# A change to a kernel

A Trainium2 kernel in raw Bass. Each change is traced through the code before it is run; then its result is given, and at the end why.

## The inputs

From the reference program:

~~~python
kernel_name = 'mk_lm_tower_d1_tok_ids1024_r4_835627'
~~~

The reference program's inputs, by name, type and shape:

~~~text
x: int32 [4, 512]
L0_tok_weight: float32 [256, 50257]
L0_tok_bias: float32 [256]
L0_attn_Wq: float32 [256, 128]
L0_attn_Wk: float32 [256, 128]
L0_attn_Wv: float32 [256, 256]
L0_attn_Wgk1: float32 [256, 16]
L0_attn_Wgk2: float32 [16, 128]
L0_attn_bgk2: float32 [128]
L0_attn_Wg: float32 [256, 256]
L0_attn_gnw: float32 [16]
L0_attn_Wo: float32 [256, 256]
L0_ffn_wq: float32 [256, 256]
L0_ffn_wk: float32 [256, 256]
L0_ffn_wv: float32 [256, 256]
L0_ffn_wo: float32 [256, 256]
L0_ffn_w_router: float32 [256, 8]
L0_ffn_wg: float32 [8, 256, 704]
L0_ffn_wu: float32 [8, 256, 704]
L0_ffn_wd: float32 [8, 704, 256]
L0_ffn_g1: float32 [256]
L0_ffn_g2: float32 [256]
~~~

## The kernel

This version passes the check below. Parts that the changes do not touch are left out, as marked.

~~~python
from contextlib import ExitStack
import numpy as np
import concourse.bass as bass
from concourse import mybir
ALU = mybir.AluOpType
ACT = mybir.ActivationFunctionType
AX = mybir.AxisListType
F32 = mybir.dt.float32
F16 = mybir.dt.float16
I32 = mybir.dt.int32
P = 128
B, T, D = 4, 512, 256
KC = D // P
TT = T // P
NT = B * TT
H = 16
# ... lines 17 to 21 left out
UH, U = 8, B * H // 8
VW = UH * (HD + 1) + 32 - (HD + 1)
ST = 64
X, HID, TOP = 8, 704, 2
# ... lines 26 to 82 left out
    def take(self, *shape, dtype=F32):
        n = int(np.prod(shape))
        words = n if dtype != F16 else n // 2
        assert self.at + words <= self.words, (self.at, words, self.words)
        ap = self.tensor[:, self.at:self.at + words]
        self.at += words
        if dtype != F32:
            ap = ap.bitcast(dtype)
        if len(shape) > 1:
            names = "abcd"[:len(shape)]
            ap = ap.rearrange(f"p ({' '.join(names)}) -> p {' '.join(names)}",
                              **{k: v for k, v in zip(names, shape)})
        return ap
# ... lines 96 to 110 left out
    def __init__(self, eng, sem, base=0):
        self.eng, self.sem, self.base, self.n = eng, sem, base, 0
    def after(self, ins):
        self.n += 1
        ins.then_inc(self.sem, 1)
        self.eng.wait_ge(self.sem, self.base + self.n)
def linear_attention(nc, ctx, s):
    ar = Arena(s.scratch, s.scratch_words)
    xn = ar.take(TT, D)
# ... lines 120 to 143 left out
    mv = ar.take(TT, 2)
    rstd = ar.take(TT)
    ps, c = s.psum, s.const
    oT = lambda k: ps[:, 4 + k, :]
    v_of = lambda t: vz[:, t, :, 0:4:3, :]
    names = ["h", "mv", "rstd", "xn", "xTp", "xT", "z1p", "z1", "gkp", "qp", "kp", "vp", "v", "gp", "th", "sg", "zb",
             "lsig", "ls", "dout", "exps", "kst", "qx", "ksTp", "ksT", "ap", "att", "used", "sp", "sadd", "oT", "sq",
             "msp", "ln", "rinv", "og", "yp", "dve", "act", "pool"]
    sem = {n: ctx.enter_context(nc.semaphore("gla_" + n)) for n in names}
    block = ctx.enter_context(nc.Block())
    @block.gpsimd
    def _(eng):
# ... lines 156 to 163 left out
        for b in range(B):
            eng.wait_ge(sem["mv"], b + 1)
            if b:
                eng.wait_ge(sem["xn"], b * TT)
            o.after(eng.tensor_scalar(rstd, mv[:, :, 1], 1e-5, None, ALU.add))
            eng.tensor_tensor(rstd, rstd, c("powers")[:, 0:TT], ALU.pow).then_inc(sem["rstd"], 1)
    @block.scalar
    def _(eng):
        eng.wait_ge(s.const_in, 48)
        o = Order(eng, sem["act"])
        def x_and_low_rank(b):
            for k in range(KC):
                eng.wait_ge(sem["xTp"], b * KC + k + 1)
                eng.activation(xT[:, k, :], ps[:, k, :], ACT.Copy).then_inc(sem["xT"], 1)
            eng.wait_ge(sem["z1p"], b + 1)
            eng.activation(z1T[0:LOW, :], ps[0:LOW, 6, :], ACT.Copy).then_inc(sem["z1"], 1)
        def decays(b):
            eng.wait_ge(sem["zb"], b + 1)
            o.after(eng.activation(e1, zb, ACT.Abs))
            o.after(eng.activation(e1, e1, ACT.Exp, scale=-1.0))
            eng.activation(e1, e1, ACT.Ln, bias=1.0).then_inc(sem["lsig"], 1)
            for t in range(TT):
                eng.wait_ge(sem["vp"], b * 2 + t // 2 + 1)
                eng.activation(v_of(t), ps[:, t // 2, t % 2 * D:(t % 2 + 1) * D].rearrange(
                    "p (a j d) -> p a j d", j=2, d=DV), ACT.Copy).then_inc(sem["v"], 1)
            eng.wait_ge(sem["ls"], b + 1)
            eng.activation(e_in, ls, ACT.Exp, scale=1.0 / 16).then_inc(sem["exps"], 1)
            eng.activation(e_inv, ls, ACT.Exp, scale=-1.0 / 16).then_inc(sem["exps"], 1)
            eng.wait_ge(sem["dout"], b + 1)
            eng.activation(e_out, e_out, ACT.Exp, scale=1.0 / 16).then_inc(sem["exps"], 1)
            eng.wait_ge(sem["ksTp"], b + 1)
            eng.activation(ksT, ps[:, 0, :].rearrange("p (t n) -> p t n", t=TT), ACT.Copy).then_inc(sem["ksT"], 1)
            for k in range(KC):
# ... lines 197 to 201 left out
                eng.activation(th, ps[:, 6 + k, :], ACT.Tanh, scale=0.5).then_inc(sem["th"], 1)
        def one_over_rms(b):
            for k in range(KC):
                eng.wait_ge(sem["msp"], b * KC + k + 1)
                eng.activation(ogT[:, k, :], ps[:, 2 + k, :], ACT.Ln, bias=c("eps")).then_inc(sem["ln"], 1)
            for k in range(KC):
                eng.wait_ge(sem["ln"], b * KC + k + 1)
                eng.activation(ogT[:, k, :], ogT[:, k, :], ACT.Exp, scale=-0.5).then_inc(sem["rinv"], 1)
        x_and_low_rank(0)
        for b in range(B):
            decays(b)
            for k in range(KC):
                eng.wait_ge(sem["oT"], b + 1)
                if b:
                    eng.wait_ge(sem["yp"], b * 2)
                eng.activation(ogT[:, k, :], oT(k), ACT.Square).then_inc(sem["sq"], 1)
            if b + 1 < B:
# ... lines 219 to 221 left out
    def _(eng):
        eng.wait_ge(s.const_in, 48)
        def transposes(b):
            for k in range(KC):
                for t in range(TT):
                    if k == 0:
                        eng.wait_ge(sem["xn"], b * TT + t + 1)
                    m = eng.transpose(ps[:, k, t * P:(t + 1) * P], xn[:, t, k * P:(k + 1) * P], c("ident"))
                m.then_inc(sem["xTp"], 1)
        def project(bank, w, n, name):
            for k in range(KC):
                m = eng.matmul(ps[0:n, bank, :], w[:, k, :], xT[:, k, :], start=k == 0, stop=k == KC - 1)
            m.then_inc(sem[name], 1)
        def gate_projections(b):
            eng.wait_ge(s.gla_w_in, s.gla_w_n)
            eng.wait_ge(sem["xT"], (b + 1) * KC)
            project(6, s.wgk1, LOW, "z1p")
        def projections(b):
# ... lines 240 to 243 left out
            project(2, s.gwq, P, "qp")
            project(3, s.gwk, P, "kp")
# ... lines 246 to 251 left out
            project(6, s.wvg[:, :, D:D + P], P, "gp")
            eng.wait_ge(sem["zb"], b + 1)
            project(7, s.wvg[:, :, D + P:2 * D], P, "gp")
        def chunks(b):
            eng.wait_ge(sem["v"], (b + 1) * TT)
            eng.wait_ge(sem["kst"], b + 1)
            for t in range(TT):
                m = eng.transpose(ps[:, 0, t * P:(t + 1) * P], ks[:, t, :], c("ident"))
# ... lines 260 to 297 left out
            m.then_inc(sem["oT"], 1)
# ... lines 299 to 314 left out
        for b in range(B):
            chunks(b)
            eng.wait_ge(sem["att"], (b + 1) * TT * G)
            if b + 1 < B:
                transposes(b + 1)
            mean_squares(b)
            if b + 1 < B:
# ... lines 322 to 325 left out
    def _(eng):
# ... lines 327 to 331 left out
        def moments(b):
            hb = s.h[:, b * TT:(b + 1) * TT, :]
            eng.wait_ge(s.rows_in[b], 16 * TT)
            o.after(eng.tensor_tensor(hb, hb, spread(s.tok_bias, 1, TT), ALU.add))
# ... lines 336 to 339 left out
            for t in range(TT):
                m = eng.bn_aggr(mv[:, t, :], stats[:, t, :])
# ... lines 342 to 345 left out
            m.then_inc(sem["mv"], 1)
        def layernorm(b):
            eng.wait_ge(sem["mv"], b + 1)
# ... lines 349 to 351 left out
            for t in range(TT):
                eng.tensor_scalar(xn[:, t, :], s.h[:, b * TT + t, :], mv[:, t, 0:1], rstd[:, t:t + 1],
                                  ALU.subtract, ALU.mult).then_inc(sem["xn"], 1)
        def gate_bias(b):
            eng.wait_ge(sem["gkp"], b + 1)
            eng.tensor_scalar(zb, ps[:, 7, :], s.bgk2, None, ALU.add).then_inc(sem["zb"], 1)
        def queries_and_keys(b):
# ... lines 359 to 361 left out
            eng.tensor_tensor_scan(ls, c("subreset"), zb, 0.0, ALU.mult, ALU.add).then_inc(sem["ls"], 1)
# ... lines 363 to 370 left out
            o.after(eng.scalar_tensor_tensor(qd, ps[:, 2, :].rearrange("p (t n) -> p t n", n=P), DK ** -0.5, ei,
                                             ALU.mult, ALU.mult))
# ... lines 373 to 375 left out
            o.after(eng.tensor_tensor(ka[:, :, lo], kp[:, :, lo], ev[:, :, lo], ALU.mult))
            o.after(eng.tensor_tensor(kb[:, :, hi], kp[:, :, hi], ev[:, :, hi], ALU.mult))
            eng.wait_ge(sem["exps"], (b + 1) * 3)
            o.after(eng.tensor_tensor(kb[:, :, lo], kp[:, :, lo], eo[:, :, lo], ALU.mult))
            o.after(eng.tensor_tensor(ks[:, :, hi], kp[:, :, hi], eo[:, :, hi], ALU.mult))
            eng.tensor_tensor(ks[:, :, lo], kb[:, :, lo], ei[:, :, P - 1:P].broadcast_to([P, TT, SUB]),
                              ALU.mult).then_inc(sem["kst"], 1)
            eng.wait_ge(sem["kst"], b + 1)
            for j in range(HPG):
                m = eng.tensor_scalar(qx[:, j, :, :], qd, c("headmask")[:, j:j + 1], None, ALU.mult)
# ... lines 386 to 389 left out
            o.after(eng.tensor_tensor(qi[:, :, hi], qd[:, :, hi], ei[:, :, SUB - 1:SUB].broadcast_to([P, TT, SUB]),
                                      ALU.mult))
            o.after(eng.tensor_tensor(dec.unsqueeze(2), ei[:, :, SUB - 1:SUB], ei[:, :, P - 1:P], ALU.mult))
        def gate(b):
            for k in range(KC):
                eng.wait_ge(sem["th"], b * KC + k + 1)
                eng.scalar_tensor_tensor(sg[:, k, :], th, 1.0, ps[:, 6 + k, :], ALU.add, ALU.mult)\
                   .then_inc(sem["sg"], 1)
                eng.wait_ge(sem["sg"], b * KC + k + 1)
        def chunks(b):
            for t in range(TT):
                for g in range(G):
# ... lines 402 to 405 left out
                    eng.tensor_tensor(att[:, g, :, :], ps[:, g, :].rearrange("p (j n) -> p j n", j=HPG),
                                      spread(c("upto"), 1, HPG), ALU.mult).then_inc(sem["att"], 1)
                    if g == 1 and t < TT - 1:
                        eng.wait_ge(sem["sp"], b * (TT - 1) + t + 1)
                        own = dstate if t else state[:, 1, :]
                        m = eng.tensor_tensor(own, ps[:, 7, 0:D], c("headblock"), ALU.mult)
                        if t:
                            o.after(m)
                            m = eng.scalar_tensor_tensor(state[:, (t + 1) % 2, :], state[:, t % 2, :],
                                                         dec[:, t:t + 1], dstate, ALU.mult, ALU.add)
                        m.then_inc(sem["sadd"], 1)
                        eng.wait_ge(sem["sadd"], b * (TT - 1) + t + 1)
                if b + 1 < B and t == 1:
                    moments(b + 1)
                if b + 1 < B and t == 2:
                    layernorm(b + 1)
        def normalise(b):
            for k in range(KC):
                eng.wait_ge(sem["rinv"], b * KC + k + 1)
                o.after(eng.scalar_tensor_tensor(ogT[:, k, :], oT(k), s.gnw_half, ogT[:, k, :], ALU.mult, ALU.mult))
                eng.tensor_tensor(ogT[:, k, :], ogT[:, k, :], sg[:, k, :], ALU.mult).then_inc(sem["og"], 1)
        def add_outputs(b):
            for i in range(2):
                eng.wait_ge(sem["yp"], b * 2 + i + 1)
                hh = s.h[:, b * TT + 2 * i:b * TT + 2 * i + 2, :]
                eng.tensor_tensor(hh, hh, ps[:, 4 + i, :].rearrange("p (t d) -> p t d", t=2),
                                  ALU.add).then_inc(sem["h"], 1)
# ... lines 433 to 435 left out
        for b in range(B):
            queries_and_keys(b)
            gate(b)
            if b:
                add_outputs(b - 1)
            chunks(b)
            if b + 1 < B:
                gate_bias(b + 1)
            normalise(b)
# ... lines 445 to 451 stand in the diff
    nT = oT
    qk = ar.take(2, 2 * UH * HD)
    rot = ar.take(2 * UH * HD)
    sq = ar.take(TT, UH, ST, dtype=F16)
    sk = ar.take(TT, UH, ST, dtype=F16)
    qT = ar.take(2, UH // 2, T, dtype=F16)
# ... lines 458 to 464 left out
    stats, mv, rn = ar.take(TT, 6), ar.take(B, TT, 2), ar.take(B, 2, TT)
    ssq, r2 = ar.take(TT), ar.take(TT)
    junk = ar.take(D)
    stage = ar.take(2, HID)
    ps, c = s.psum, s.const
    OUT, TAIL, MAXB, STK = 3, 4, 5, 7
    at = {0: 0, 1: 4, 3: 7, 2: 8}
    names = ["mv", "rn", "n1", "n1Tp", "n1T", "pj", "va", "qkr", "rope", "hi", "stk", "sTp", "stT", "mp", "mx",
             "neg", "s2Tp", "q2T", "pp", "exp", "pv", "oq", "oqTp", "on", "oTp", "oT", "yp", "x", "g", "ssq", "r2",
             "n2", "nTp", "nT", "lp", "lg", "split", "w0", "w1", "dve", "act", "pool"]
    sem = {n: ctx.enter_context(nc.semaphore("att_" + n)) for n in names}
    block = ctx.enter_context(nc.Block())
    has_next = lambda u: u + 1 < U
    new_sequence = lambda u: u >= 0 and u % 2 == 0 and u // 2 + 1 < B
    closing = lambda u: u >= 2 and u % 2 == 0
    routing_turn = lambda u: u >= 3 and u % 2
# ... lines 481 to 492 stand in the diff
            if n >= 2:
                eng.wait_ge(sem["split"], n - 1)
            eng.dma_start(stage[:, n % 2, :], s.wgu_dram[n % 2][n // 2]).then_inc(sem[f"w{n % 2}"], 16)
# ... lines 496 to 514 stand in the diff
            if u >= 2:
                eng.wait_ge(sem["pv"], (u - 1) * UH)
            hv = lambda a: a.rearrange("p (h d) -> p h d", d=HD)
            eng.activation(vh[:, u % 2, t, :, 0:HD], hv(ps[:, MAXB + t % 2, 2 * UH * HD:3 * UH * HD]), ACT.Copy)\
               .then_inc(sem["va"], 1)
            eng.wait_ge(sem["rope"], n + 1)
            if u:
                eng.wait_ge(sem["s2Tp"], u * 2)
            two = lambda a: a.rearrange("p h (j d) -> p h j d", d=HD)
            q, k = hv(qk[:, t % 2, 0:UH * HD]), hv(qk[:, t % 2, UH * HD:2 * UH * HD])
            eng.activation(two(sq[:, t, :, 0:2 * HD]), spread(q, 2, 2), ACT.Copy, scale=HD ** -0.5)\
               .then_inc(sem["hi"], 1)
            eng.activation(two(sk[:, t, :, 0:3 * HD])[:, :, 0:3:2, :], spread(k, 2, 2), ACT.Copy)\
               .then_inc(sem["hi"], 1)
        def stacks_out(u, t):
            eng.wait_ge(sem["sTp"], u * TT + t + 1)
# ... lines 531 to 538 stand in the diff
        def exponentials(u, h):
            n = u * UH + h
            eng.wait_ge(sem["pp"], n + 1)
            if n >= 2:
                eng.wait_ge(sem["pv"], n - 1)
            src = ps[:, 0:3, :].rearrange("p a n -> p (a n)")[:, 0:10 * P]
            eng.activation(pT[:, n % 2, :], src, ACT.Exp).then_inc(sem["exp"], 1)
        def quad_out(quad):
# ... lines 547 to 549 left out
            eng.activation(oq, ps[:, OUT, :], ACT.Copy).then_inc(sem["oq"], 1)
        def tail_out(name, b, k):
            eng.wait_ge(sem[name + "p"], b * KC + k + 1)
            if name == "oT" and b:
                eng.wait_ge(sem["lp"], b)
            if name == "nT":
                eng.wait_ge(sem["yp"], (b + 1) * 2)
            eng.activation(oT[:, k, :], ps[:, TAIL, :], ACT.Copy).then_inc(sem[name], 1)
# ... lines 558 to 607 stand in the diff
        for k in range(KC):
            tail_out("oT", B - 1, k)
        squares(B - 1)
        for k in range(KC):
            tail_out("nT", B - 1, k)
# ... lines 613 to 626 stand in the diff
                eng.wait_ge(sem["n1T"], (u // 2 + 1) * KC)
                if u:
                    eng.wait_ge(sem["mx"], u * TT * UH)
            if t >= 2:
                eng.wait_ge(sem["va"], n - 1)
            w = s.wqkv.rearrange("p k (j g n) -> p k j g n", j=3, g=2)
            for k in range(KC):
                m = eng.matmul(ps[:, MAXB + t % 2, 0:3 * UH * HD], n1T[:, k, t * P:(t + 1) * P],
                               w[:, k, :, u % 2, :], start=k == 0, stop=k == KC - 1)
            m.then_inc(sem["pj"], 1)
        def stack_up(u, t):
            n = u * TT + t
            eng.wait_ge(sem["stk"], n + 1)
            if t:
                eng.wait_ge(sem["stT"], 2 * n)
            for i, stack in enumerate((sq, sk)):
                for a in range(UH // 2):
                    at_word = (i * UH // 2 + a) * P // 2
                    m = eng.transpose(ps[:, STK, at_word:at_word + P // 2].bitcast(F16),
                                      stack[:, t, 2 * a:2 * a + 2, :].rearrange("p h d -> p (h d)"), s.ident16)
            m.then_inc(sem["sTp"], 1)
        def max_scores(u, t, hs):
            eng.wait_ge(sem["stT"], 2 * (u * TT + t + 1))
            for h in hs:
                n = (u * TT + t) * UH + h
                if t == 0 and h < 2:
                    eng.wait_ge(sem["va"], (u + 1) * TT)
                else:
                    eng.wait_ge(sem["mx"], n - 1)
                rows, bank = slice(h % 2 * ST, (h % 2 + 1) * ST), MAXB + n % 2
                eng.matmul(ps[:, bank, 0:(t + 1) * P], qT[rows, u % 2, h // 2, t * P:(t + 1) * P],
# ... lines 658 to 668 stand in the diff
                                      sq[:, t, 2 * a:2 * a + 2, :].rearrange("p h d -> p (h d)"), s.ident16)
                if t % 2:
                    m.then_inc(sem["s2Tp"], 1)
        def scores(u, h):
            n = u * UH + h
# ... lines 674 to 694 left out
        def queries_back(quad):
            eng.wait_ge(sem["oq"], quad + 1)
            if quad:
                eng.wait_ge(sem["on"], quad)
            for t in range(TT):
                m = eng.transpose(ps[:, TAIL, t * P:(t + 1) * P], oq[:, t * P:(t + 1) * P], c("ident"))
            m.then_inc(sem["oqTp"], 1)
        def heads_up(b, k):
            eng.wait_ge(sem["on"], 4 * (b + 1))
            if k:
                eng.wait_ge(sem["oT"], b * KC + k)
            for t in range(TT):
                m = eng.transpose(ps[:, TAIL, t * P:(t + 1) * P], heads[:, t, k * P:(k + 1) * P], c("ident"))
            m.then_inc(sem["oTp"], 1)
        def output_projection(b, i):
            eng.wait_ge(sem["oT"], (b + 1) * KC)
            for t in (2 * i, 2 * i + 1):
                for k in range(KC):
                    m = eng.matmul(ps[:, TAIL, (t % 2) * D:(t % 2 + 1) * D], oT[:, k, t * P:(t + 1) * P],
                                   s.wo[:, k, :], start=k == 0, stop=k == KC - 1)
            m.then_inc(sem["yp"], 1)
        def n2_up(b, k):
            eng.wait_ge(sem["n2"], (b + 1) * TT)
            if k:
                eng.wait_ge(sem["nT"], b * KC + k)
            for t in range(TT):
                m = eng.transpose(ps[:, TAIL, t * P:(t + 1) * P], s.n2[:, b * TT + t, k * P:(k + 1) * P], c("ident"))
            m.then_inc(sem["nTp"], 1)
        def router(b):
            eng.wait_ge(sem["nT"], (b + 1) * KC)
            for t in range(TT):
                for k in range(KC):
                    m = eng.matmul(ps[:, TAIL, t * X:(t + 1) * X], nT[:, k, t * P:(t + 1) * P], s.wr[:, k, :],
                                   start=k == 0, stop=k == KC - 1)
            m.then_inc(sem["lp"], 1)
        def turn(u):
            last = (u - 3) // 2
            def step(h):
                if u >= 0:
                    if h < UH - 1:
                        scores(u, h + 1)
                    weighted_values(u, h)
            if has_next(u):
                project(u + 1, 0)
                project(u + 1, 1)
            if u >= 0:
                eng.wait_ge(sem["q2T"], (u + 1) * TT)
                scores(u, 0)
# ... lines 743 to 798 stand in the diff
        for i in range(2):
            if i:
                eng.wait_ge(sem["g"], (B - 1) * 2 + 1)
            output_projection(B - 1, i)
        eng.wait_ge(sem["g"], B * 2)
        for k in range(KC):
            n2_up(B - 1, k)
        router(B - 1)
    @block.vector
    def _(eng):
# ... lines 809 to 812 left out
        def moments(b):
# ... lines 814 to 817 left out
            for t in range(TT):
                m = eng.bn_aggr(mv[:, b, t, :], stats[:, t, :])
                if t < TT - 1:
                    m.then_inc(sem["dve"], 1)
            o.n += TT - 1
# ... lines 823 to 832 stand in the diff
            if n >= 2:
                eng.wait_ge(sem["hi"], 2 * (n - 1))
            qkp = v3(ps[:, MAXB + t % 2, 0:2 * UH * HD])
            cos, sin = (c(name)[:, t * HD:(t + 1) * HD] for name in ("cos", "sin"))
            o.after(eng.tensor_tensor(v3(qk[:, t % 2]), qkp, spread(cos, 1, 2 * UH), ALU.mult))
            o.after(eng.tensor_tensor(v3(rot)[:, :, 0:half], qkp[:, :, half:HD], spread(sin[:, 0:half], 1, 2 * UH),
                                      ALU.mult))
            eng.tensor_tensor(v3(rot)[:, :, half:HD], qkp[:, :, 0:half], spread(sin[:, half:HD], 1, 2 * UH),
                              ALU.mult).then_inc(sem["qkr"], 1)
            eng.wait_ge(sem["qkr"], n + 1)
            eng.tensor_tensor(qk[:, t % 2], qk[:, t % 2], rot, ALU.add).then_inc(sem["rope"], 1)
            eng.wait_ge(sem["rope"], n + 1)
        def low_halves(u, t):
# ... lines 846 to 848 left out
            o.after(eng.scalar_tensor_tensor(sq[:, t, :, 2 * HD:3 * HD], v3(qk[:, t % 2, 0:UH * HD]), HD ** -0.5,
                                             sq[:, t, :, 0:HD], ALU.mult, ALU.subtract))
# ... lines 851 to 853 left out
        def maxima(u, t, hs):
            for h in hs:
                n = (u * TT + t) * UH + h
                eng.wait_ge(sem["mp"], n + 1)
                eng.tensor_reduce(mx[:, t, h:h + 1], ps[:, MAXB + n % 2, 0:(t + 1) * P], AX.X, ALU.max)\
                   .then_inc(sem["mx"], 1)
            if hs[-1] == UH - 1:
                eng.wait_ge(sem["mx"], n + 1)
                eng.wait_ge(sem["sTp"], (u + 1) * TT)
                eng.tensor_scalar(sq[:, t, :, 3 * HD:3 * HD + 1], mx[:, t, :].unsqueeze(2), -1.0, None, ALU.mult)\
                   .then_inc(sem["neg"], 1)
                eng.wait_ge(sem["neg"], u * TT + t + 1)
        def divided(quad):
            eng.wait_ge(sem["oqTp"], quad + 1)
            out = ps[:, TAIL, :].rearrange("p (t h d) -> p t h d", t=TT, h=4)
            o.after(eng.reciprocal(rden.unsqueeze(3), out[:, :, :, HD:HD + 1]))
            if quad >= 4:
                eng.wait_ge(sem["oTp"], quad // 4 * KC)
            q = quad % 4
# ... lines 873 to 896 stand in the diff
            eng.wait_ge(sem["lp"], b + 1)
            eng.tensor_copy(s.logits[:, b * TT:(b + 1) * TT, :],
                            ps[:, TAIL, 0:TT * X].rearrange("p (t x) -> p t x", t=TT)).then_inc(sem["lg"], 1)
        def turn(u):
            if has_next(u):
                rotate(u + 1, 0)
                rotate(u + 1, 1)
            if u >= 1:
# ... lines 905 to 927 stand in the diff
            if has_next(u):
                maxima(u + 1, 2, range(UH))
            if closing(u):
# ... lines 931 to 943 stand in the diff
            if k < KC - 1:
                o.after(m)
        m.then_inc(s.att_w_in, 1)
        o.after(eng.memset(sq[:, :, :, 3 * HD:ST], 0.0))
        o.after(eng.memset(sk[:, :, :, 3 * HD:ST], 0.0))
        o.after(eng.memset(sk[:, :, :, 3 * HD:3 * HD + 1], 1.0))
# ... lines 950 to 961 stand in the diff
        logits(B - 1)
def routing(nc, ctx, s):
    ar = Arena(s.scratch, s.scratch_words)
    ar.at = s.wd_words
    stage = ar.take(DQ, DC, D)
    tx = lambda: ar.take(NT, X)
    eq, one1, one2, lg2, both, pref, tot = (tx() for _ in range(7))
    m1, m2, pick, w1s, w2s = (ar.take(NT) for _ in range(5))
    incl, excl, tot_e = ar.take(X, NT), ar.take(X, NT), ar.take(X, NT)
    n_t, end_t = ar.take(X), ar.take(X)
    slot = ar.take(2, NT)
    cmp_t, own = ar.take(XT, X), ar.take(XT)
    tiles_i = ar.tensor[:, ar.at:ar.at + X].bitcast(I32)
    ps, c = s.psum, s.const
    names = ["both", "cnt", "slots", "e", "we", "dve", "pad", "wd0", "wd1", "wd2", "hi", "lo"]
    sem = {n: ctx.enter_context(nc.semaphore("route_" + n)) for n in names}
    block = ctx.enter_context(nc.Block())
    @block.vector
    def _(eng):
        o = Order(eng, sem["dve"])
        eng.memset(stage[HC[-1][1]:P, DQ - 1, DC - 1, :], 0.0).then_inc(sem["pad"], 1)
        def first_of_the_largest(values, top, onehot):
            o.after(eng.tensor_reduce(top, values, AX.X, ALU.max))
            o.after(eng.tensor_tensor(eq, values, spread(top, 2, X), ALU.is_equal))
            o.after(eng.tensor_tensor(eq, eq, spread(c("rank8"), 1, NT), ALU.mult))
            o.after(eng.tensor_reduce(pick, eq, AX.X, ALU.max))
            o.after(eng.tensor_tensor(onehot, eq, spread(pick, 2, X), ALU.is_equal))
        lg = s.logits[:, :, :]
        first_of_the_largest(lg, m1, one1)
        o.after(eng.scalar_tensor_tensor(lg2, one1, -3e38, lg, ALU.mult, ALU.add))
        first_of_the_largest(lg2, m2, one2)
        eng.tensor_tensor(both, one1, one2, ALU.add).then_inc(sem["both"], 1)
        eng.tensor_tensor(w2s, m2, m1, ALU.subtract).then_inc(sem["e"], 1)
        eng.wait_ge(sem["we"], 1)
        o.after(eng.tensor_scalar(w1s, w2s, 1.0, None, ALU.add))
        o.after(eng.reciprocal(s.w[:, 0, :], w1s))
        o.after(eng.tensor_tensor(s.w[:, 1, :], w2s, s.w[:, 0, :], ALU.mult))
        eng.wait_ge(sem["cnt"], 1)
        o.after(eng.tensor_copy(pref, ps[:, 0, 0:NT * X].rearrange("p (t e) -> p t e", e=X)))
        o.after(eng.tensor_copy(tot_e, ps[:, 1, 0:NT * X].rearrange("p (t e) -> p e t", e=X)))
        o.after(eng.tensor_tensor_scan(incl.rearrange("p e t -> p (e t)"), c("ereset"),
                                       tot_e.rearrange("p e t -> p (e t)"), 0.0, ALU.mult, ALU.add))
        o.after(eng.tensor_tensor(excl, incl, tot_e, ALU.subtract))
        o.after(eng.tensor_scalar(tiles_i, incl[:, :, NT - 1], P - 1.0, None, ALU.add))
        o.after(eng.tensor_scalar(tiles_i, tiles_i, 7, None, ALU.arith_shift_right))
        o.after(eng.tensor_copy(n_t, tiles_i))
        o.after(eng.tensor_tensor_scan(end_t, c("ones")[:, 0:X], n_t, 0.0, ALU.mult, ALU.add))
        o.after(eng.tensor_tensor(cmp_t, spread(end_t, 1, XT), spread(c("tileno"), 2, X), ALU.is_le))
        o.after(eng.tensor_reduce(own, cmp_t, AX.X, ALU.add))
        o.after(eng.tensor_scalar(s.expert[:, :], own, X - 1.0, None, ALU.min))
        o.after(eng.tensor_tensor(n_t, end_t, n_t, ALU.subtract))
        o.after(eng.tensor_scalar(n_t, n_t, float(P), None, ALU.mult))
        o.after(eng.tensor_tensor(excl, excl, spread(n_t, 2, NT), ALU.add))
        o.after(eng.tensor_tensor(pref, pref, excl.rearrange("p e t -> p t e"), ALU.add))
        for i, onehot in enumerate((one1, one2)):
            o.after(eng.tensor_tensor(lg2, onehot, pref, ALU.mult))
            o.after(eng.tensor_reduce(slot[:, i, :], lg2, AX.X, ALU.add))
        eng.tensor_copy(s.slots[:, :, :], slot).then_inc(sem["slots"], 1)
        for n in range(X * DQ):
            eng.wait_ge(sem["hi"], n + 1)
            eng.scalar_tensor_tensor(s.wd[:, n * DC:(n + 1) * DC, 1, :], stage[:, n % DQ, :, :], W_SCALE,
                                     s.wd[:, n * DC:(n + 1) * DC, 0, :], ALU.mult, ALU.subtract).then_inc(sem["lo"], 1)
    @block.scalar
    def _(eng):
        eng.wait_ge(sem["e"], 1)
        eng.activation(w2s, w2s, ACT.Exp).then_inc(sem["we"], 1)
        for n in range(X * DQ):
            eng.wait_ge(sem[f"wd{n % DQ}"], 16 * DC * (n // DQ + 1))
            eng.activation(s.wd[:, n * DC:(n + 1) * DC, 0, :], stage[:, n % DQ, :, :], ACT.Copy, scale=W_SCALE)\
               .then_inc(sem["hi"], 1)
    @block.tensor
    def _(eng):
        eng.wait_ge(sem["both"], 1)
        rhs = both.rearrange("p t e -> p (t e)")
        eng.matmul(ps[:, 0, 0:NT * X], c("before"), rhs, start=True, stop=True)
        eng.matmul(ps[:, 1, 0:NT * X], c("ones"), rhs, start=True, stop=True).then_inc(sem["cnt"], 1)
    @block.sync
    def _(eng):
        eng.wait_ge(sem["pad"], 1)
        for n in range(X * DQ):
# ... lines 1042 to 1048 left out
    def _(eng):
        eng.wait_ge(s.rows_zeroed, 16)
        eng.wait_ge(sem["slots"], 1)
        for t in range(NT):
            for i in range(TOP):
                eng.indirect_dma_start(
                    out=s.rows, out_offset=bass.IndirectOffsetOnAxis(ap=s.slots[:, i, t:t + 1], axis=0),
                    in_=s.n2[:, t, :], in_offset=None).then_inc(s.rows_out, 16)
        eng.wait_ge(s.rows_out, 16 * NT * TOP)
def experts(nc, ctx, s):
    ar = Arena(s.scratch, s.scratch_words)
    ar.at = s.wd_words
# ... lines 1061 to 1067 left out
    ps, c = s.psum, s.const
    names = ["x0", "x1", "xTp", "xTh", "xT", "gp", "sil", "hid", "hTp", "hTh", "lo4", "hT", "yp", "y", "out0", "out1"]
    sem = {n: ctx.enter_context(nc.semaphore("exp_" + n)) for n in names}
    block = ctx.enter_context(nc.Block())
    rows = lambda dram, j: dram[bass.ds(j * P, P), :]
    def turns(tile, eng):
# ... lines 1074 to 1079 left out
        for j in range(2 * pairs + 3, XT):
            tile(j, j % 2, (j + 1) // 2 + 1, last=j == XT - 1)
    @block.sync
    def _(eng):
        for r in range(2):
            eng.dma_start(xin[:, r, :], rows(s.rows, r)).then_inc(sem[f"x{r}"], 16)
        def tile(j, r, nth, first=False, last=False):
# ... lines 1087 to 1095 left out
    def _(eng):
        def load(r, nth):
            eng.wait_ge(sem[f"x{r}"], 16 * nth)
            for k in range(KC):
                m = eng.transpose(ps[:, 6, k * P:(k + 1) * P], xin[:, r, k * P:(k + 1) * P], c("ident"))
            m.then_inc(sem["xTp"], 1)
        def down(j, e, first=False):
# ... lines 1103 to 1106 left out
            for q, (_, size) in enumerate(HC):
# ... lines 1108 to 1113 left out
        def expert(j):
            return eng.value_load(s.expert[0:1, bass.ds(j, 1)], min_val=0, max_val=X - 1)
        def tile(j, r, nth, first=False, last=False):
# ... lines 1117 to 1132 left out
            if not last:
# ... lines 1134 to 1137 left out
            for q, (h0, n) in enumerate(HC):
                m = eng.transpose(ps[0:n, 4 + q // 4, (q % 4) * P:(q % 4 + 1) * P], hid[:, r, h0:h0 + n], c("ident"))
            m.then_inc(sem["hTp"], 1)
            if last:
# ... lines 1142 to 1147 left out
    def _(eng):
        def x_high(j, r):
            eng.wait_ge(sem["xTp"], j + 1)
            eng.activation(xT[:, r, 0, :, :], ps[:, 6, 0:D].rearrange("p (k n) -> p k n", k=KC), ACT.Copy)\
               .then_inc(sem["xTh"], 1)
        def tile(j, r, nth, first=False, last=False):
            if first:
                x_high(0, 0)
            for u in range(2):
                eng.wait_ge(sem["gp"], 2 * j + u + 1)
                eng.activation(hid[:, r, u * HH:(u + 1) * HH], ps[:, 2 * u, 0:HH], ACT.Silu, scale=1 / W_SCALE)\
                   .then_inc(sem["sil"], 1)
            if not last:
# ... lines 1161 to 1164 left out
            eng.activation(hT[:, 0, 0:full, :], chunk(full), ACT.Copy).then_inc(sem["hTh"], 1)
            eng.activation(hT[0:rest, 0, full, :], chunk(full + 1)[0:rest, full, :], ACT.Copy).then_inc(sem["hTh"], 1)
        turns(tile, eng)
    @block.vector
    def _(eng):
# ... lines 1170 to 1173 left out
        def result(j, r, stored):
# ... lines 1175 to 1177 left out
            eng.tensor_scalar(y[:, r, :], ps[:, 7, 0:D], 1 / W_SCALE, None, ALU.mult).then_inc(sem["y"], 1)
        def tile(j, r, nth, first=False, last=False):
            if first:
                x_low(0, 0)
            for u in range(2):
                eng.wait_ge(sem["sil"], 2 * j + u + 1)
                half = hid[:, r, u * HH:(u + 1) * HH]
                eng.scalar_tensor_tensor(half, ps[:, 2 * u + 1, 0:HH], 1 / W_SCALE, half, ALU.mult, ALU.mult)\
                   .then_inc(sem["hid"], 1)
            if not last:
# ... lines 1188 to 1195 left out
            if last:
                result(j, r, j // 2)
        turns(tile, eng)
def combine(nc, ctx, s, out):
    ar = Arena(s.scratch, s.scratch_words)
    got = ar.take(NT * TOP, D)
    names = ["y"]
    sem = {n: ctx.enter_context(nc.semaphore("comb_" + n)) for n in names}
    back = [ctx.enter_context(nc.semaphore(f"comb_back{i}")) for i in range(NT)]
    done = ctx.enter_context(nc.semaphore("comb_done"))
# ... lines 1206 to 1208 left out
    def _(eng):
# ... lines 1210 to 1215 left out
    def _(eng):
        for t in range(NT):
            eng.wait_ge(back[t], 16 * TOP)
            for i in range(TOP):
                m = eng.scalar_tensor_tensor(s.h[:, t, :], got[:, t * TOP + i, :], s.w[:, i, t:t + 1], s.h[:, t, :],
                                             ALU.mult, ALU.add)
# ... lines 1222 to 1224 left out
    def _(eng):
        for t in range(0, NT, 2):
            eng.wait_ge(sem["y"], (t + 2) * TOP)
            eng.dma_start(out_t[:, t:t + 2, :], s.h[:, t:t + 2, :]).then_inc(done, 16)
        eng.wait_ge(done, 16 * NT // 2)
class Shared:
    pass
def build(nc, a, out):
    s = Shared()
    with ExitStack() as ctx:
        sb = lambda name, shape, dt=F32: ctx.enter_context(nc.sbuf_tensor(name, shape, dt))
        sem = lambda name: ctx.enter_context(nc.semaphore(name))
        s.psum = ctx.enter_context(nc.psum_tensor("psum", [P, 8, 512], F32))
# ... lines 1238 to 1240 left out
        s.junk = sb("junk", [P, 4])
# ... lines 1242 to 1252 left out
        s.n2 = sb("n2", [P, NT, D])
        w3 = lambda name, n: sb(name, [P, KC, n])
        early = Arena(s.n2[:, :, :].rearrange("p t d -> p (t d)"), NT * D)
# ... lines 1256 to 1267 left out
        s.rows_out, s.rows_zeroed = sem("rows_out"), sem("rows_zeroed")
# ... lines 1269 to 1274 left out
        s.rows_in = [sem(f"rows_in{b}") for b in range(B)]
        s.gla_w_n, s.vec_n = 16 * 7, 16 * 3 + 1
        s.logits = sb("logits", [P, NT, X])
        s.wqkv, s.wo, s.wr = w3("wqkv", 3 * D), w3("wo", D), w3("wr", X)
        s.g1_t = sb("g1", [P, KC]); s.g1 = s.g1_t[:, :]
        s.g2_t = sb("g2", [P, D]); s.g2 = s.g2_t[:, :]
# ... lines 1281 to 1284 left out
        with block:
            @block.sync
            def _(eng):
# ... lines 1288 to 1304 left out
                eng.dma_start(s.g2, a["g2"].partition_broadcast(P)).then_inc(s.att_w_in, 16)
# ... lines 1306 to 1308 left out
                eng.dma_start(s.rows.rearrange("(j p) d -> p j d", p=P), spread(zero, 1, XT)).then_inc(s.rows_zeroed, 16)
            @block.vector
            def _(eng):
# ... lines 1312 to 1314 left out
                eng.tensor_scalar(s.gnw_half, s.gnw_half, 0.5, None, ALU.mult).then_inc(s.vec_in, 1)
# ... lines 1316 to 1353 left out
~~~

## The check

Each version is built for the chip and then run in the instruction-level simulator with its race detector on. The run must end, and the outputs must be finite and agree with the reference within bounds. A version can fail by a data race, a semaphore race, a deadlock, NaN or inf, wrong values, a read of memory that it has not written, or a refusal by the build. The simulator fills memory that was never written with NaN and refuses most reads of bytes that still belong to an earlier tile.

## Change 1, to the kernel above

~~~diff
--- before.py
+++ after.py
@@ -445,7 +445,7 @@
         add_outputs(B - 1)
 def softmax_attention(nc, ctx, s):
     ar = Arena(s.scratch, s.scratch_words)
-    xn = ar.take(TT, D)
+    x = ar.take(TT, D)
     heads = ar.take(TT, D)
     n1T = ar.take(KC, T)
     oT = ar.take(KC, T)
@@ -481,12 +481,38 @@
     @block.gpsimd
     def _(eng):
         o = Order(eng, sem["pool"])
-        for n in range(2 * X * KC):
+        def split(n):
             eng.wait_ge(sem[f"w{n % 2}"], 16 * (n // 2 + 1))
             w, w16 = stage[:, n % 2, :], (s.wg, s.wu)[n % 2]
             o.after(eng.tensor_scalar(w, w, W_SCALE, None, ALU.mult))
             o.after(eng.tensor_copy(w16[:, n // 2, 0, :], w))
             eng.tensor_tensor(w16[:, n // 2, 1, :], w, w16[:, n // 2, 0, :], ALU.subtract).then_inc(sem["split"], 1)
+        def norm_factors(b):
+            eng.wait_ge(sem["mv"], b + 1)
+            eng.tensor_scalar(rn[:, b, 0, :], mv[:, b, :, 1], 1e-5, None, ALU.add).then_inc(sem["pool"], 1)
+            eng.tensor_scalar(rn[:, b, 1, :], mv[:, b, :, 1], 1.0 + 1e-6, 1e-11, ALU.mult, ALU.add)\
+               .then_inc(sem["pool"], 1)
+            o.n += 2
+            eng.wait_ge(sem["pool"], o.n)
+            r = rn[:, b].rearrange("p a t -> p (a t)")
+            eng.tensor_tensor(r, r, c("powers")[:, 0:2 * TT], ALU.pow).then_inc(sem["rn"], 1)
+        def rms_factors(b):
+            eng.wait_ge(sem["ssq"], (b + 1) * TT)
+            o.after(eng.tensor_scalar(r2, ssq, 1.0 / D, 1e-6, ALU.mult, ALU.add))
+            eng.tensor_tensor(r2, r2, c("powers")[:, 0:TT], ALU.pow).then_inc(sem["r2"], 1)
+        chunks = iter(range(2 * X * KC))
+        def splits(n):
+            for _ in range(n):
+                split(next(chunks))
+        norm_factors(0)
+        for u in range(-1, U):
+            splits(1 if u in (-1, U - 1) else 2)
+            if new_sequence(u):
+                norm_factors(u // 2 + 1)
+            splits(1 if u in (-1, U - 1) else 2)
+            if closing(u):
+                rms_factors(u // 2 - 1)
+        rms_factors(B - 1)
     @block.sync
     def _(eng):
         for n in range(2 * X * KC):
@@ -496,19 +522,9 @@
     @block.scalar
     def _(eng):
         o = Order(eng, sem["act"])
-        def norm_factors(b):
-            eng.wait_ge(sem["mv"], b + 1)
-            eng.activation(rn[:, b, 0, :], mv[:, b, :, 1], ACT.Ln, bias=c("eps")).then_inc(sem["act"], 1)
-            eng.activation(rn[:, b, 1, :], mv[:, b, :, 1], ACT.Ln, scale=1.0 + 1e-6, bias=c("eps11"))\
-               .then_inc(sem["act"], 1)
-            o.n += 2
-            eng.wait_ge(sem["act"], o.n)
-            r = rn[:, b].rearrange("p a t -> p (a t)")
-            eng.activation(r, r, ACT.Exp, scale=-0.5).then_inc(sem["rn"], 1)
-        def n1_out(b):
-            for k in range(KC):
-                eng.wait_ge(sem["n1Tp"], b * KC + k + 1)
-                eng.activation(n1T[:, k, :], ps[:, (STK, TAIL)[k], :], ACT.Copy).then_inc(sem["n1T"], 1)
+        def n1_out(b, k):
+            eng.wait_ge(sem["n1Tp"], b * KC + k + 1)
+            eng.activation(n1T[:, k, :], ps[:, STK, :], ACT.Copy).then_inc(sem["n1T"], 1)
         def v_and_high(u, t):
             n = u * TT + t
             eng.wait_ge(sem["qkr"], n + 1)
@@ -531,8 +547,8 @@
             both = ps[:, STK, :].bitcast(F16).rearrange("p (s a n) -> p s a n", s=2, n=P)
             for i, dst in enumerate((qT, kT)):
                 eng.activation(dst[:, u % 2, :, t * P:(t + 1) * P], both[:, i], ACT.Copy).then_inc(sem["stT"], 1)
-        def shifted_q_out(u):
-            for t in range(TT):
+        def shifted_q_out(u, ts):
+            for t in ts:
                 eng.wait_ge(sem["s2Tp"], u * 2 + t // 2 + 1)
                 two = ps[:, (STK, TAIL)[t // 2], :].bitcast(F16).rearrange("p (s a n) -> p s a n", s=2, n=P)
                 eng.activation(qT[:, u % 2, :, t * P:(t + 1) * P], two[:, t % 2], ACT.Copy).then_inc(sem["q2T"], 1)
@@ -558,50 +574,55 @@
         def squares(b):
             eng.wait_ge(sem["g"], (b + 1) * 2)
             for t in range(TT):
-                eng.activation(junk, xn[:, t, :], ACT.Square, accum_out=ssq[:, t:t + 1]).then_inc(sem["ssq"], 1)
+                eng.activation(junk, x[:, t, :], ACT.Square, accum_out=ssq[:, t:t + 1]).then_inc(sem["ssq"], 1)
                 eng.wait_ge(sem["ssq"], b * TT + t + 1)
-            o.after(eng.activation(r2, ssq, ACT.Ln, scale=1.0 / D, bias=c("eps6")))
-            eng.activation(r2, r2, ACT.Exp, scale=-0.5).then_inc(sem["r2"], 1)
         def turn(u):
             def step(h):
                 if u >= 0:
                     exponentials(u, h)
-            if has_next(u):
-                v_and_high(u + 1, 0)
             step(0)
             if u >= 1:
                 quad_out(2 * u - 1)
             if has_next(u):
+                v_and_high(u + 1, 0)
                 v_and_high(u + 1, 1)
-            for h in (1, 2):
-                step(h)
-                if has_next(u):
-                    stacks_out(u + 1, h - 1)
-                    v_and_high(u + 1, h + 1)
-                if closing(u):
-                    tail_out("oT", u // 2 - 1, h - 1)
-                if routing_turn(u):
-                    tail_out("nT", (u - 3) // 2, h - 1)
-            if new_sequence(u):
-                norm_factors(u // 2 + 1)
+            step(1)
+            if has_next(u):
+                stacks_out(u + 1, 0)
+            if closing(u):
+                tail_out("oT", u // 2 - 1, 0)
+            step(2)
+            if has_next(u):
+                stacks_out(u + 1, 1)
+                v_and_high(u + 1, 2)
+                v_and_high(u + 1, 3)
+            if closing(u):
+                tail_out("oT", u // 2 - 1, 1)
+            if routing_turn(u):
+                tail_out("nT", (u - 3) // 2, 0)
             step(3)
             if has_next(u):
                 stacks_out(u + 1, 2)
-                stacks_out(u + 1, 3)
+            if routing_turn(u):
+                tail_out("nT", (u - 3) // 2, 1)
             step(4)
             if u >= 0:
                 quad_out(2 * u)
+            if has_next(u):
+                stacks_out(u + 1, 3)
             step(5)
+            if new_sequence(u):
+                n1_out(u // 2 + 1, 0)
             step(6)
+            if new_sequence(u):
+                n1_out(u // 2 + 1, 1)
             if closing(u):
                 squares(u // 2 - 1)
             step(7)
             if has_next(u):
-                shifted_q_out(u + 1)
-            if new_sequence(u):
-                n1_out(u // 2 + 1)
-        norm_factors(0)
-        n1_out(0)
+                shifted_q_out(u + 1, range(TT))
+        for k in range(KC):
+            n1_out(0, k)
         for u in range(-1, U):
             turn(u)
         quad_out(2 * U - 1)
@@ -613,14 +634,15 @@
     @block.tensor
     def _(eng):
         eng.wait_ge(s.att_w_in, s.att_w_n)
-        def n1_transposes(b):
+        def n1_up(b, k):
             eng.wait_ge(sem["n1"], (b + 1) * TT)
-            if b:
-                eng.wait_ge(sem["q2T"], (2 * b) * TT)
-            for k in range(KC):
-                for t in range(TT):
-                    m = eng.transpose(ps[:, (STK, TAIL)[k], t * P:(t + 1) * P], xn[:, t, k * P:(k + 1) * P], c("ident"))
-                m.then_inc(sem["n1Tp"], 1)
+            if k:
+                eng.wait_ge(sem["n1T"], b * KC + k)
+            elif b:
+                eng.wait_ge(sem["stT"], 2 * (2 * b) * TT)
+            for t in range(TT):
+                m = eng.transpose(ps[:, STK, t * P:(t + 1) * P], s.n2[:, b * TT + t, k * P:(k + 1) * P], c("ident"))
+            m.then_inc(sem["n1Tp"], 1)
         def project(u, t):
             n = u * TT + t
             if t == 0:
@@ -658,11 +680,12 @@
                            kT[rows, u % 2, h // 2, 0:(t + 1) * P], start=True, stop=True)
                 eng.matmul(ps[:, bank, t * P:(t + 1) * P], s.ident16, s.future_k,
                            start=False, stop=True, skip_group_check=True).then_inc(sem["mp"], 1)
-        def shifted_q(u):
-            for t in range(TT):
+        def shifted_q(u, ts):
+            for t in ts:
                 eng.wait_ge(sem["neg"], u * TT + t + 1)
                 if t == 0:
                     eng.wait_ge(sem["stT"], 2 * (u + 1) * TT)
+                    eng.wait_ge(sem["n1T"], min((u + 1) // 2 + 1, B) * KC)
                 for a in range(UH // 2):
                     at_word = (t % 2 * UH // 2 + a) * P // 2
                     m = eng.transpose(ps[:, (STK, TAIL)[t // 2], at_word:at_word + P // 2].bitcast(F16),
@@ -743,56 +766,71 @@
             step(0)
             if u >= 1:
                 queries_back(2 * u - 1)
-            for h in (1, 2):
-                step(h)
-                if closing(u):
-                    heads_up(u // 2 - 1, h - 1)
-                if routing_turn(u):
-                    eng.wait_ge(sem["on"], 2 * u)
-                    n2_up(last, h - 1)
-                if has_next(u):
-                    stack_up(u + 1, h - 1)
-                    project(u + 1, h + 1)
+            step(1)
+            if closing(u):
+                heads_up(u // 2 - 1, 0)
+            if has_next(u):
+                stack_up(u + 1, 0)
+                project(u + 1, 2)
+                project(u + 1, 3)
+            step(2)
+            if closing(u):
+                heads_up(u // 2 - 1, 1)
+            if routing_turn(u):
+                eng.wait_ge(sem["on"], 2 * u)
+                n2_up(last, 0)
+            if has_next(u):
+                stack_up(u + 1, 1)
             step(3)
             if closing(u):
                 output_projection(u // 2 - 1, 0)
             if routing_turn(u):
-                router(last)
+                n2_up(last, 1)
             if has_next(u):
                 stack_up(u + 1, 2)
-                stack_up(u + 1, 3)
                 max_scores(u + 1, 0, range(UH))
             step(4)
             if u >= 0:
                 if closing(u):
                     eng.wait_ge(sem["g"], (u // 2 - 1) * 2 + 1)
                 if routing_turn(u):
-                    eng.wait_ge(sem["lg"], last + 1)
+                    eng.wait_ge(sem["nT"], (last + 1) * KC)
                 queries_back(2 * u)
             if has_next(u):
+                stack_up(u + 1, 3)
                 max_scores(u + 1, 1, range(UH))
             step(5)
             if closing(u):
                 eng.wait_ge(sem["on"], 2 * u + 1)
                 output_projection(u // 2 - 1, 1)
+            if routing_turn(u):
+                eng.wait_ge(sem["on"], 2 * u + 1)
+                router(last)
+            if new_sequence(u):
+                n1_up(u // 2 + 1, 0)
             if has_next(u):
                 max_scores(u + 1, 2, range(UH))
             step(6)
+            if new_sequence(u):
+                n1_up(u // 2 + 1, 1)
             if has_next(u):
                 max_scores(u + 1, 3, range(UH // 2))
             step(7)
             if has_next(u):
+                shifted_q(u + 1, (0, 1))
                 max_scores(u + 1, 3, range(UH // 2, UH))
                 if u >= 0:
                     eng.wait_ge(sem["on"], 2 * u + 1)
                 if closing(u):
                     eng.wait_ge(sem["g"], (u // 2) * 2)
-                shifted_q(u + 1)
-            if new_sequence(u):
-                n1_transposes(u // 2 + 1)
-        n1_transposes(0)
+                if routing_turn(u):
+                    eng.wait_ge(sem["lg"], last + 1)
+                shifted_q(u + 1, (2, 3))
+        for k in range(KC):
+            n1_up(0, k)
         for u in range(-1, U):
             turn(u)
+        eng.wait_ge(sem["lg"], B - 1)
         queries_back(2 * U - 1)
         for k in range(KC):
             heads_up(B - 1, k)
@@ -823,10 +861,13 @@
             m.then_inc(sem["mv"], 1)
             eng.wait_ge(sem["mv"], b + 1)
             eng.wait_ge(sem["dve"], o.n)
-        def normalised(b, factor, done):
-            for t in range(TT):
-                eng.tensor_scalar(xn[:, t, :], s.h[:, b * TT + t, :], mv[:, b, t, 0:1], rn[:, b, factor, t:t + 1],
+        def normalised(b, factor, out, done):
+            for t in range(TT):
+                eng.tensor_scalar(out[:, t, :], s.h[:, b * TT + t, :], mv[:, b, t, 0:1], rn[:, b, factor, t:t + 1],
                                   ALU.subtract, ALU.mult).then_inc(sem[done], 1)
+        def rmsnormed(b):
+            eng.wait_ge(sem["rn"], b + 1)
+            normalised(b, 1, s.n2[:, b * TT:(b + 1) * TT, :], "n1")
         def rotate(u, t):
             n = u * TT + t
             eng.wait_ge(sem["pj"], n + 1)
@@ -873,24 +914,22 @@
             hq = heads[:, :, q * 4 * HD:(q + 1) * 4 * HD].rearrange("p t (h d) -> p t h d", h=4)
             eng.tensor_tensor(hq, out[:, :, :, 0:HD], spread(rden, 3, HD), ALU.mult).then_inc(sem["on"], 1)
             eng.wait_ge(sem["on"], quad + 1)
-        def layernorm_again(b):
-            nonlocal_n1 = min(b + 2, B) * KC
-            eng.wait_ge(sem["n1Tp"], nonlocal_n1)
-            normalised(b, 0, "x")
+        def layernormed(b):
+            eng.wait_ge(sem["ssq"], b * TT)
+            normalised(b, 0, x, "x")
         def add_attention(b, i):
             eng.wait_ge(sem["yp"], b * 2 + i + 1)
             eng.wait_ge(sem["x"], (b + 1) * TT)
-            x2 = xn[:, 2 * i:2 * i + 2, :]
+            x2 = x[:, 2 * i:2 * i + 2, :]
             eng.tensor_tensor(x2, x2, ps[:, TAIL, :].rearrange("p (t d) -> p t d", t=2), ALU.add)\
                .then_inc(sem["g"], 1)
             eng.wait_ge(sem["g"], b * 2 + i + 1)
         def n2_and_h(b):
             hb = s.h[:, b * TT:(b + 1) * TT, :]
-            o.after(eng.tensor_tensor(hb, hb, xn, ALU.add))
+            o.after(eng.tensor_tensor(hb, hb, x, ALU.add))
             eng.wait_ge(sem["r2"], b + 1)
-            eng.wait_ge(s.rows_zeroed, 16)
-            for t in range(TT):
-                eng.scalar_tensor_tensor(s.n2[:, b * TT + t, :], xn[:, t, :], r2[:, t:t + 1], s.g2,
+            for t in range(TT):
+                eng.scalar_tensor_tensor(s.n2[:, b * TT + t, :], x[:, t, :], r2[:, t:t + 1], s.g2,
                                          ALU.mult, ALU.mult).then_inc(sem["n2"], 1)
             eng.wait_ge(sem["n2"], (b + 1) * TT)
         def logits(b):
@@ -905,23 +944,26 @@
                 divided(2 * u - 1)
             if has_next(u):
                 low_halves(u + 1, 0)
-                rotate(u + 1, 2)
                 low_halves(u + 1, 1)
+            if routing_turn(u):
+                n2_and_h((u - 3) // 2)
             if new_sequence(u):
                 moments(u // 2 + 1)
             if has_next(u):
+                rotate(u + 1, 2)
                 rotate(u + 1, 3)
+            if closing(u):
+                layernormed(u // 2 - 1)
+            if has_next(u):
                 low_halves(u + 1, 2)
-            if closing(u):
-                layernorm_again(u // 2 - 1)
-            if has_next(u):
                 low_halves(u + 1, 3)
             if closing(u):
                 add_attention(u // 2 - 1, 0)
-            if routing_turn(u):
-                logits((u - 3) // 2)
             if has_next(u):
                 maxima(u + 1, 0, range(UH))
+            if new_sequence(u):
+                rmsnormed(u // 2 + 1)
+            if has_next(u):
                 maxima(u + 1, 1, range(UH))
             if u >= 0:
                 divided(2 * u)
@@ -931,13 +973,10 @@
                 add_attention(u // 2 - 1, 1)
             if has_next(u):
                 maxima(u + 1, 3, range(UH // 2))
-            if closing(u):
-                n2_and_h(u // 2 - 1)
+            if routing_turn(u):
+                logits((u - 3) // 2)
             if has_next(u):
                 maxima(u + 1, 3, range(UH // 2, UH))
-            if new_sequence(u):
-                eng.wait_ge(sem["rn"], u // 2 + 2)
-                normalised(u // 2 + 1, 1, "n1")
         moments(0)
         for k in range(KC):
             m = eng.tensor_scalar(s.wqkv[:, k, :], s.wqkv[:, k, :], s.g1[:, k:k + 1], None, ALU.mult)
@@ -950,12 +989,12 @@
         for u in range(2):
             o.after(eng.memset(va[:, u, :, UH * (HD + 1):VW], 0.0))
             o.after(eng.memset(vh[:, u, :, :, HD:HD + 1], 1.0))
-        eng.wait_ge(sem["rn"], 1)
-        normalised(0, 1, "n1")
+        eng.wait_ge(s.rows_zeroed, 16)
+        rmsnormed(0)
         for u in range(-1, U):
             turn(u)
         divided(2 * U - 1)
-        layernorm_again(B - 1)
+        layernormed(B - 1)
         for i in range(2):
             add_attention(B - 1, i)
         n2_and_h(B - 1)
~~~

### Trace

Step 1. Hunks in order.
- Arena: `xn` becomes `x`, same size.
- Pool: `split(n)`, `norm_factors`, `rms_factors`, an iterator of chunks; semaphores `mv`, `rn`, `ssq`, `r2`, `pool`, `split`; operand `c("powers")`.
- ACT: norm factors and the r2 Ln/Exp are gone; `n1_out(b, k)` reads bank STK (7) only; the turn is reordered.
- PE: `n1_up(b, k)` reads `s.n2`; `shifted_q` takes a list of t and an added `n1T` wait; the turn is reordered, with new `lg`/`nT`/`on` waits.
- DVE: `normalised` gets a destination, `rmsnormed` writes `s.n2`, `layernormed` writes `x`; `n2_and_h` moves to the routing turn; the `rows_zeroed` wait moves to the front.

Step 2. Pool chunk count. U = 4*16/8 = 8, so u runs -1..7. Turns -1 and 7 take 1+1 chunks each, the seven others 2+2: 4 + 28 = 32 = 2*X*KC. `next(chunks)` never runs dry and nothing is left over. `new_sequence` holds for u = 0, 2, 4, giving norm factors 1, 2, 3. `closing` holds for 2, 4, 6, giving rms 0, 1, 2, then `rms_factors(3)`.

Step 3. Pool operands. All are in SBUF. `ALU.pow` with `c("powers")` already runs on this engine in the first phase, with `[:, 0:TT]`. Here `0:2*TT` = 8 columns are needed; the definition is left out, so its width stays open. The arithmetic is var+1e-5 and var*(1+1e-6)+1e-11, both to the power -0.5, as before. Both adds count on `pool`, `o.n += 2`, and the wait precedes the in-place pow, which also covers one Q7 core running ahead of another.

Step 4. Does `ssq`/`r2` get overwritten too early? ACT `squares(b+1)` waits `g >= (b+2)*2`. Those increments come from `add_attention(b+1, ...)` in turn 2b+4, after `n2_and_h(b)` in turn 2b+3, which waited `r2 >= b+1`; Pool had then finished reading ssq through `o.after`. The same chain, with the wait on `n2` in `n2_and_h`, covers Pool's next write of `r2`. For b+1 = 3, `n2_and_h(2)` is in turn 7 and `add_attention(3)` after the loop. Ordered.

Step 5. `x`. `layernormed(b)` waits `ssq >= b*TT`, so ACT is done with the old x; DVE's own reads ended with the wait on `n2`. `n2_and_h(b)` comes one turn after both adds, with `r2` proving that squares finished. No other writer of x exists between turns 2b+2 and 2b+3.

Step 6. `s.n2` holds normed rows and later the final n2. `rmsnormed(b)` writes tiles 4b..4b+3 in turn 2b-2; PE transposes them after `n1 >= (b+1)*TT`. `n2_and_h(b)` overwrites them in turn 2b+3. PE's reads precede n1Tp, ACT's n1T, the projections and `pj`, on which DVE's `rotate` waits. The early arena lies in the same bytes; the zeroing DMA is covered by `rows_zeroed` before `rmsnormed(0)`, which stands in for the wait removed from `n2_and_h`. The other takes in that arena are left out.

Step 7. Turn -1 by hand. PE: `n1_up(0,0)`; k=1 waits n1T 1; ACT `n1_out(0,0)` gives it. Project 0, 1. DVE rotates 0, 1; ACT v 0, 1 gives va 2, hi 4. DVE lows 0, 1. PE stack 0, projects 2 and 3 (va 1, 2), stack 1 (stT 2 from ACT's `stacks_out(0,0)`). ACT v 2, 3 need rotates 2, 3, which need hi 2 and 4: met. PE stack 2, then `max_scores(0,0)` with va 4. Does DVE stall at the end of `maxima(0,0)` on sTp 4? The eighth score needs only mx 6, so PE goes on to stack 3, needing stk 4 (low 3, before maxima) and stT 6 (`stacks_out(0,2)`). sTp reaches 4 and DVE continues.

Step 8. Same point for u >= 0. PE has `queries_back(2u)` before stack 3: it wants oq 2u+1, issued by ACT after exponential 4 and before `stacks_out(u+1, 3)`. Closing adds g, from `add_attention(.,0)` ahead of maxima 0; routing adds nT, issued by ACT after its step 3. No cycle back to DVE's sTp wait.

Step 9. New-sequence turn, u = 0. `n1_up(1,0)` waits n1 8, from `rmsnormed(1)` between maxima 0 and 1, and stT 2*2*4 = 16, all stacks of unit 1, given by ACT before its step 5. That drains STK. k=1 waits n1T 3, given before ACT's step 6. ACT overwrites n1T only after n1Tp; the projections of unit 1 are earlier matmuls on PE, and the Trainium skill on TensorE states that MATMULs complete in program order.
`shifted_q(1, (0,1))` waits `min((1+1)//2+1, 4)*2` = 4 = both n1T of sequence 1. For unit 0 it is 2, for unit 2 it is 4, for unit 7 min(5,4)*2 = 8; all are issued by then.

Step 10. Shifted q before the last maxima. ACT may overwrite the t=0,1 columns of qT while PE runs `max_scores(u+1, 3, 4..7)`. Those read qT at t=3 only, and kT; scores for t = 0, 1 completed earlier. s2Tp counts at odd t, once per pair. Columns t = 2, 3 follow all max scores. Disjoint.

Step 11. Bank TAIL (4) in closing turn 2. queries_back(3); heads_up 0 waits on 4, and k=1 waits oT 1; projection 0 waits oT 2; queries_back(4) waits g 1; projection 1 waits on 5; shifted_q(2,3) waits on 5 and g 2. Each writer follows the prior reader. ACT squares, between its steps 6 and 7, needs g 2: DVE reaches it after maxima 2, whose scores PE issued before step 6.

Step 12. Routing turn 3. `n2_up(0,0)` waits on 6 and n2 4; DVE's `n2_and_h(0)` follows lows 0, 1, and r2 comes from turn 2's squares through Pool, whose splits wait on loads only. n2_up 1 waits nT 1, issued after v 3, which needs rotate 3, after `n2_and_h`: served. queries_back(6) waits nT 2; router waits on 7; shifted_q(2,3) waits lg 1, from logits after half of maxima 3. Those scores precede PE's step 7. Closed.

Step 13. Last turn, u = 7: router(2) waits on 15, from `divided(14)`; logits(2) gives lg 3; PE then waits `lg >= B - 1` = 3 before queries_back(15). The tail reuses lp 4, nT 8, g 8, all produced. Pool's `rms_factors(3)` waits ssq 16, from `squares(B - 1)`.

Step 14. Weighing. No cycle or unordered pair was found. The riskiest new access is the reuse of `s.n2` for normed rows, closed by `eng.wait_ge(s.rows_zeroed, 16)` and by the `pj` chain. What stays open is the unseen width of `powers` and the unseen contents of the early arena. A pass is the forecast.

Verdict before the run: it passes the check (chance of passing: 82 in 100).

### Result

The version passed the check.

## Why change 1 passed

A near version failed with a data race:

~~~text
PsumBankConflict: PSUM bank conflict (core 0): PE WRITE(psum) and the earlier DVE READ(psum) both use PSUM bank 4, partitions 0-31, and nothing orders them: the earlier instruction is DVE instruction #876 and engine PE is only synchronized with DVE instructions through #875.
Prior Instruction I-6766 : DVE TensorCopy wait:S[att_lp]>=3 out=[dt.float32@logits_set+64:[[128, 128], [1, 32]]] in=[dt.float32@psum_set+2048:[[4096, 128], [1, 32]]]  update:S[att_lg]++1
[cut]
~~~

From that version to this one:

~~~diff
--- before.py
+++ after.py
@@ -831,4 +831,5 @@
         for u in range(-1, U):
             turn(u)
+        eng.wait_ge(sem["lg"], B - 1)
         queries_back(2 * U - 1)
         for k in range(KC):
~~~

The easiest place to break is PSUM bank 4 (`TAIL`) at the end of the last turn. `router(last)` used to come early, and `eng.wait_ge(sem["lg"], last + 1)` stood before `queries_back(2 * u)` in every routing turn. The change puts the router after that call and moves the `lg` wait to just before `shifted_q(u + 1, (2, 3))`, under `if has_next(u):`. Turn 7 is a routing turn without a next unit, so it skips the wait.

`router(2)` then writes bank 4, DVE's `logits(2)` copies it out, and PE's next writer of the bank is `queries_back(2 * U - 1)`. Its own waits, `oq` and `on`, concern quads 15 and 14, not the copy. `eng.wait_ge(sem["lg"], B - 1)`, value 3, orders them.

The near version lacks only that line. Its message names the DVE read: a TensorCopy waiting `S[att_lp]>=3`, input at `psum_set+2048` (4 × 512, bank 4), 32 columns = `TT * X`, raising `att_lg`. The PE instruction is not named; the transposes of `queries_back(15)` are the likely one. The rule comes from the message and from the Trainium skill on PSUM: accesses by two engines to one bank and quadrant must be ordered. Neither version was run on a chip.

The trace in hindsight. The forecast was right. Step 13 decided it: `logits(2)` gives lg 3 and PE waits for `lg >= B - 1` = 3 before `queries_back(15)`. It did not say that turn 7 skips the in-turn wait, and step 14 ranked the reuse of `s.n2` as riskier. Steps 3 and 6 left the width of `powers` and the other takes of the early arena open, since those lines are left out; the pass settles both for the simulator.

To carry over. When a wait that frees a PSUM bank is moved under a has-next condition, run the last turn by hand and find which wait orders the bank's reader before the first writer after the loop.
